# A change to a kernel

A Trainium2 kernel in Tile. Each change is traced through the code before it is run; then its result is given, and at the end why.

## The kernel

This version passes the check below. Parts that the changes do not touch are left out, as marked.

~~~python
import heapq
from contextlib import ExitStack
import numpy as np
import concourse.bass as bass
import concourse.tile as tile
from concourse import mybir
from concourse._compat import with_exitstack
from concourse.masks import make_identity
F32 = mybir.dt.float32
I32 = mybir.dt.int32
AF = mybir.ActivationFunctionType
ALU = mybir.AluOpType
AX = mybir.AxisListType
P = 128
B, S, D = 32, 512, 512
E, I = 8, 2048
CAP = 1024
TC = S // P
DC = D // P
IC = I // P
EPS = 1e-5
FILTER0 = float(np.exp(4.5j * np.arctan(np.log(1e-10))).real)
UNFILLED = float(1 << 20)
def _constants():
    sig = lambda v: 1.0 / (1.0 + np.exp(-v))
    gain = (
        0.4 * (0.9 * 0.5 + 0.1 * sig(0.7))
        + 0.3 * (0.9 * 0.5 + 0.1 * sig(0.8))
        + 0.3 * (0.9 * 0.5 + 0.1 * sig(0.6))
    )
    h = S // 2
    n = np.arange(h, dtype=np.float64)
# ... lines 33 to 39 stand in the diff
            herm[0] = filt3[0].real
            herm[1:] = filt3[k[1:]] + np.conj(filt3[S - k[1:]])
        else:
            herm[:] = filt3[k] + np.conj(filt3[S - k])
        pack = lambda z: np.concatenate([z.real, z.imag], axis=1)
        f, q, i = pack(e), pack(e * herm), pack(e)
        if c == 0:
            alt = 1.0 - 2.0 * (n % 2)
            f[:, P] = i[:, P] = alt
            q[:, P] = alt * filt3[h].real
# ... lines 50 to 57 stand in the diff
    beta = 2 * 1 + 1 - 2 * 1.5
    wave = 1.0 + 0.1 * np.sin(alpha * lam) * np.cos(-2.0 * lam + beta * lam**2)
    wave = wave.reshape(TC, P).T
    f = lambda a: np.ascontiguousarray(a, dtype=np.float32)
    return {"fwd": f(fwd), "fwdq": f(fwdq), "inv": f(inv), "wave": f(wave)}, float(gain)
def _bc(ap, shape):
    return ap.to_broadcast(shape)
@with_exitstack
def tile_xattn_ffn(ctx: ExitStack, tc: tile.TileContext, a: dict, gain: float):
    nc = tc.nc
    n_tok = B * S
    n_slot = E * CAP
    const = ctx.enter_context(tc.tile_pool(name="const", bufs=1))
    dram = ctx.enter_context(tc.tile_pool(name="dram", bufs=1, space=bass.MemoryType.DRAM))
    tokbuf = dram.tile([n_tok, D], F32, name="tokbuf")
# ... lines 73 to 79 left out
    marks = attention_and_routing(tc, a, gain, ident, gamma, beta, tokbuf, meta)
    experts(tc, a, ident, gamma, beta, tokbuf, meta, marks)
class Timeline:
    def __init__(self):
        self.heap, self.count = [], 0
    def at(self, t, f, *args):
        heapq.heappush(self.heap, (t, self.count, f, args))
        self.count += 1
    def steps(self, t, dt, gen):
        def step():
            for _ in gen:
                yield dt
        self.at(t, step)
    def run(self):
        while self.heap:
            t, _, f, args = heapq.heappop(self.heap)
# ... lines 96 to 100 left out
def in_order(tc, first):
    last = {}
# ... lines 103 to 110 left out
        last[ins.engine] = ins.name
def rsqrt(nc, pool, x, n, name, most, tag):
    y = pool.tile([P, n], F32, tag=f"rs_y{tag}", bufs=1 + (tag == "n"), name=f"rs_{name}", padded_shape=[P, most])
    bits = pool.tile([P, n], I32, tag=f"rs_i{tag}", bufs=1 + (tag == "n"), name=f"rsi_{name}", padded_shape=[P, most])
# ... lines 115 to 118 left out
    t = pool.tile([P, n], F32, tag=f"rs_t{tag}", bufs=1 + (tag == "n"), name=f"rst_{name}", padded_shape=[P, most])
    for _ in range(3):
# ... lines 121 to 126 left out
def exp(nc, pool, x, n, name, most):
    tile1 = lambda tag, dt: pool.tile([P, n], dt, tag=tag, name=f"{tag}_{name}", padded_shape=[P, most], bufs=1)
    ki, k, r, e, two = (
        tile1(t, d) for t, d in (("ex_i", I32), ("ex_k", F32), ("ex_r", F32), ("ex_e", F32), ("ex_2", I32))
    )
    nc.vector.tensor_scalar(ki, x, float(1 / np.log(2)), None, ALU.mult)
# ... lines 133 to 135 left out
    hi = 0.693359375
    nc.vector.scalar_tensor_tensor(r, k, -hi, x, ALU.mult, ALU.add)
    yield e
    nc.vector.scalar_tensor_tensor(r, k, float(hi - np.log(2)), r, ALU.mult, ALU.add)
    yield e
    c = 1 / np.cumprod(np.arange(1.0, 10.0))
# ... lines 142 to 146 left out
    nc.vector.tensor_scalar(two, k, float(1 << 23), float(127 << 23), ALU.mult, ALU.add)
    yield e
    nc.vector.scalar_tensor_tensor(e, e, 1.0, two.bitcast(F32), ALU.add, ALU.mult)
    yield e
def attention_and_routing(tc, a, gain, ident, gamma, beta, tokbuf, meta):
    nc = tc.nc
    x_in, ctx_in = a["x"], a["ctx"]
    H = TC // 2
    HS = S // 2
    L = P + 1
    Q = P // DC
# ... lines 158 to 165 stand in the diff
        pool = lambda name, bufs, **kw: es.enter_context(tc.tile_pool(name=name, bufs=bufs, **kw))
        foldp = pool("foldp", 1)
        inp = pool("inp", 1)
        xsp = pool("xsp", 1)
        fwdp = pool("fwdp", 1)
        fp = pool("fp", 1)
# ... lines 172 to 174 left out
        wp = pool("tables", 1)
        yp = pool("yp", 1)
        resp = pool("resp", 2)
        tokp = pool("tokp", 1)
        xzp = pool("xzp", 2)
        nyp = pool("nyp", 2)
        sm = pool("sm", 2)
        dr = pool("dr", 2, space=bass.MemoryType.DRAM)
        ps_f = pool("ps_f", 2, space=bass.MemoryType.PSUM)
        ps_p = pool("ps_p", 2, space=bass.MemoryType.PSUM)
        ps_t = pool("ps_t", 1, space=bass.MemoryType.PSUM)
        ps_s = pool("ps_s", 1, space=bass.MemoryType.PSUM)
# ... lines 187 to 199 stand in the diff
        gate = wp.tile([P, DC, Q], F32, name="gate")
        four = wp.tile([P, E], F32, name="four")
        ones = wp.tile([P, P], F32, name="ones")
        tri = wp.tile([P, P], F32, name="tri")
        iota8 = wp.tile([P, TC, E], F32, name="iota8")
        iota8m = wp.tile([P, TC, E], F32, name="iota8m")
        itok = wp.tile([P, TC], F32, name="itok")
        empty = wp.tile([P, E * CAP // P, 2], I32, name="empty")
        before = [None] * (B + 1)
        def load_weight(n):
            p, tag = {"k": (resp, "r"), "v": (resp, "r"), "q": (tokp, "tok")}[n]
            plain[n] = p.tile([P, DC, D], F32, tag=tag, name=f"w{n}_plain")
            nc.sync.dma_start(plain[n], rows(a[f"w{n}"]))
        def turn_weight(n, h, copy):
            copy(
                wt[n][:, :, h * HS : (h + 1) * HS].rearrange("p c (f j) -> p c f j", j=2),
                plain[n].rearrange("p c (j h f) -> p c h f j", j=2, h=2)[:, :, h],
            )
        def offsets():
            plain = prodp.tile([1, 3, D], F32, tag="pb", name="bias_plain")
            for i, n in enumerate("qkv"):
                nc.scalar.dma_start(plain[:, i, :], a[f"b{n}"])
            yield 7.5
            t = prodp.tile([1, 3, 4, HS], F32, tag="pa", name="bias_blocks")
            for i, n in enumerate("qkv"):
# ... lines 225 to 234 stand in the diff
            nc.vector.memset(ones, 1.0)
            nc.vector.memset(empty[:, :, 0], int(UNFILLED))
            nc.vector.memset(empty[:, :, 1], 0)
            nc.gpsimd.affine_select(
                tri, ones, pattern=[[1, P]], compare_op=ALU.is_gt, fill=0.0, base=0, channel_multiplier=-1
            )
            for t, pattern, by in ((iota8, [[0, TC], [1, E]], 0), (itok, [[P, TC]], 1)):
                nc.gpsimd.iota(
                    t, pattern=pattern, base=0, channel_multiplier=by, allow_small_or_imprecise_dtypes=True
                )
            tt(four, ident[:, 0:E], ident[:, Q : Q + E], ALU.add)
            for c in range(2, DC):
                tt(four, four, ident[:, c * Q : c * Q + E], ALU.add)
            nc.vector.tensor_scalar(iota8m, iota8, float(-E), None, ALU.add)
            before[0] = sm.tile([P, TC + 1, E], F32, tag="before", name="before_0", bufs=2)
            nc.vector.memset(before[0][:, 0, :], 0.0)
        def load_stats(b):
            w[b]["xs"] = xsp.tile([P, TC, D], F32, tag="xs", name=f"xs_{b}")
            nc.sync.dma_start(w[b]["xs"], tok_rows(x_in[b]))
        def stats(b, t0, t1):
            def sums(t):
                if t == 0:
                    w[b]["total"] = sm.tile([P, TC], F32, tag="total", name=f"total_{b}")
                x = w[b]["xs"][:, t, :]
                nc.scalar.activation(x, x, AF.Identity, accum_out=w[b]["total"][:, t : t + 1])
            def squares(t):
                x = w[b]["xs"][:, t, :]
                nc.scalar.activation(
                    x, x, AF.Square, bias=nmean[:, b, t : t + 1], accum_out=vsum[:, b, t : t + 1]
                )
            for t in range(TC):
                at(t0 + 0.62 * t, sums, t)
                at(t1 + 0.72 * t, squares, t)
            at(t0 + 2.6, lambda: nc.scalar.activation(nmean[:, b, :], w[b]["total"], AF.Copy, scale=-1.0 / D))
        def factors(b0, b1):
            n = (b1 - b0) * TC
            most = 8 * TC
            flat = lambda ap: ap[:, b0:b1, :].rearrange("p b t -> p (b t)")
            tile1 = lambda tag: sm.tile([P, n], F32, tag=tag, name=f"{tag}_{b0}", padded_shape=[P, most], bufs=1)
            v, nm = flat(vsum), flat(nmean)
            arg = sm.tile([P, 2 * n], F32, tag="fa", name=f"fa_{b0}", padded_shape=[P, 2 * most], bufs=1)
            nc.vector.tensor_scalar(arg[:, 0:n], v, 1.0 / D, EPS, ALU.mult, ALU.add)
# ... lines 277 to 279 left out
            for r in rsqrt(nc, sm, arg, 2 * n, f"f{b0}", 2 * most, "f"):
# ... lines 281 to 287 left out
            for s in exp(nc, sm, s0, n, f"{b0}", most):
# ... lines 289 to 294 left out
            for _ in range(10):
# ... lines 296 to 303 left out
            shape = [P, b1 - b0, TC]
            tt(fac[:, b0:b1, :], s.rearrange("p (b t) -> p b t", t=TC), _bc(wave.unsqueeze(1), shape), ALU.mult)
            yield
            tt(flat(off), flat(fac), nm, ALU.mult)
            yield
# ... lines 309 to 319 stand in the diff
                x, x, AF.Identity, bias=off[:, b, t : t + 1], scale=fac[:, b, t : t + 1]
            )
        def forward(b, src, table, tag, t):
            def mm(dc):
# ... lines 324 to 339 stand in the diff
            key = "ps", n, c
            blk = lambda: w[b]["blk", c][:, i]
            def mm(ri):
                if ri == 0:
                    w[b][key] = ps_p.tile([P, 2, D], F32, tag="psp", name=f"pp_{n}_{b}_{c}")
                for dc in range(DC):
                    lo = (c * 2 + ri) * P
                    nc.tensor.matmul(
                        w[b][key][:, ri, :], w[b][f][:, dc, lo : lo + P], wt[n][:, dc, :],
                        start=(dc == 0), stop=(dc == DC - 1),
                    )
            def nyquist():
                if "ny" not in w[b]:
                    w[b]["ny"] = nyp.tile([1, 3, D], F32, tag="ny", name=f"ny_{b}", bufs=1)
                nc.scalar.copy(w[b]["ny"][:, i, :], w[b][key][0:1, 1, :])
            def no_imaginary():
                row = w[b][key][0:1, 1, :]
                nc.scalar.activation(row, row, AF.Copy, scale=0.0)
            def halves():
                w[b]["xz", n, c] = xzp.tile([P, 2, HS], F32, tag="xz", name=f"xz_{n}_{b}_{c}")
                nc.scalar.copy(w[b]["xz", n, c][:, ::-1, :], w[b][key][:, :, HS:])
            def block(part, op):
                if ("blk", c) not in w[b]:
                    w[b]["blk", c] = blkp.tile(
                        [P, 3, 4, 2 * (P if c else L)], F32, tag=f"blk{c}", name=f"blk{c}_{b}"
                    )
                tt(blk()[:, part, 0 : 2 * P], w[b][key][:, :, 0:HS], w[b]["xz", n, c], op)
            at(t0, mm, 0)
            at(t1, mm, 1)
            done = t1 + 3.45
# ... lines 370 to 373 left out
            at(t_blk, block, slice(0, 4, 3), ALU.subtract)
            at(t_blk + 0.6, block, slice(1, 3), ALU.add)
        def nyquist_lanes(b, lo, hi, t, t_blk):
            n = hi - lo
            def out():
                w[b]["nyid", lo] = dr.tile([n, D], F32, tag=f"nyid{n}", name=f"nyid_{b}_{lo}")
                nc.sync.dma_start(
                    w[b]["nyid", lo].rearrange("n d -> (n d)").unsqueeze(0),
                    w[b]["ny"][:, lo:hi, :].rearrange("o n d -> o (n d)"),
                )
            def back():
                w[b]["nyi", lo] = nyp.tile([P, n, 2, 2], F32, tag="nyi", name=f"nyi_{b}_{lo}", padded_shape=[P, 3, 2, 2])
                with nc.allow_non_contiguous_dma(reason="one row"):
                    nc.sync.dma_start(
                        w[b]["nyi", lo], w[b]["nyid", lo].rearrange("n (h f j) -> f n h j", h=2, j=2)
                    )
            def offset():
                nc.gpsimd.dma_start(
                    w[b]["blk", 0][0:1, lo:hi, :, 0 : 2 * P], bias[lo:hi].unsqueeze(0), accum_op=ALU.add
                )
            def spread():
                lane = w[b]["nyi", lo]
                b5 = w[b]["blk", 0][:, lo:hi].rearrange("p n (r q) x -> p n r q x", r=2)[:, :, :, :, 2 * P :]
                nc.gpsimd.tensor_copy(b5[:, :, :, 0, :], lane)
                nc.gpsimd.tensor_copy(b5[:, :, 0, 1, :], lane[:, :, 0, :])
                nc.gpsimd.tensor_scalar(b5[:, :, 1, 1, :], lane[:, :, 1, :], -1.0, None, ALU.mult)
            at(t, out)
            at(t + 2.1, back)
            at(t_blk, offset)
            at(t + 4.6, spread)
        def matrix_product(b, c, second):
# ... lines 405 to 418 left out
            for g in range(2):
                for ri in range(2):
# ... lines 421 to 428 left out
                    else:
                        out = ab[ri][:, g].rearrange("p r (k j) -> p r k j", j=2)
# ... lines 431 to 435 left out
            tt(pa[:, :, 0], pa[:, :, 0], pb[:, :, 1], ALU.subtract)
# ... lines 437 to 439 left out
            o = blkp.tile([P, 8 * L], F32, tag="prod", name=f"o_{name}", bufs=2)
# ... lines 441 to 443 left out
            tt(o4[:, :, :, 0], g4[:, 0, :, :, 0], g4[:, 1, :, :, 1], ALU.subtract)
# ... lines 445 to 447 left out
        def components(b, c):
            if c == 0:
                w[b]["y"] = yp.tile([P, 2, 2, D], F32, tag="y", name=f"y_{b}")
            o5 = w[b]["o", c].rearrange("p (r q) (f j) -> p r q j f", r=2, j=2)
            if c == 0:
                lane = w[b]["nyo"] = nyp.tile([P, 2, 2], F32, tag="nyo", name=f"nyo_{b}")
                tt(lane[:, :, 0], o5[:, 0, 0, :, P], o5[:, 0, 1, :, P], ALU.add)
                tt(lane[:, :, 1], o5[:, 1, 0, :, P], o5[:, 1, 1, :, P], ALU.subtract)
                yield
            y5 = w[b]["y"][:, c].rearrange("p r (j h f) -> p r j h f", j=2, h=2)
            main = slice(0, P)
            tt(y5[:, :, :, 0, :], o5[:, :, 0, :, main], o5[:, :, 1, :, main], ALU.add)
            yield
            tt(y5[:, 0, :, 1, :], o5[:, 1, 0, :, main], o5[:, 1, 1, :, main], ALU.subtract)
            tt(y5[:, 1, :, 1, :], o5[:, 0, 1, :, main], o5[:, 0, 0, :, main], ALU.subtract)
            yield
        def nyquist_row(b, t):
# ... lines 465 to 467 left out
            def back():
                with nc.allow_non_contiguous_dma(reason="one row"):
                    marks["row"] = nc.sync.dma_start(
                        w[b]["y"][0:1, 0, 1, :].rearrange("o (g f) -> o g f", f=P),
                        w[b]["nyod"].rearrange("f (o g) -> o g f", o=1),
# ... lines 473 to 528 stand in the diff
            st = sm.tile([P, 6], F32, tag="bnst", name=f"bn_{b}_{t}")
            nc.vector.bn_stats(st, w[b]["r"][:, t, :])
            nc.vector.bn_aggr(w[b]["mv"][:, t, :], st)
        def norms(b):
            mv = w[b]["mv"]
            arg = sm.tile([P, 2, TC], F32, tag="na", name=f"na_{b}")
            nc.vector.tensor_scalar(arg[:, 0, :], mv[:, :, 1], EPS, None, ALU.add)
            yield
            nc.vector.scalar_tensor_tensor(arg[:, 1, :], arg[:, 0, :], EPS, mv[:, :, 1], ALU.mult, ALU.add)
            yield
            for r in rsqrt(nc, sm, arg.rearrange("p a t -> p (a t)"), 2 * TC, f"n{b}", 2 * TC, "n"):
                yield
            r = r.rearrange("p (a t) -> p a t", a=2)
            w[b]["rs"] = r[:, 1, :]
            w[b]["nm"] = nm = sm.tile([P, 2, TC], F32, tag="nb", name=f"nb_{b}")
            nc.vector.scalar_tensor_tensor(
                nm, r, -1.0, _bc(mv[:, :, 0].unsqueeze(1), [P, 2, TC]), ALU.mult, ALU.mult
            )
            yield
            w[b]["one"] = one = sm.tile([P, TC], F32, tag="n1", name=f"n1_{b}")
            marks["norms"] = nc.vector.tensor_scalar(one, r[:, 0, :], 1.0, None, ALU.add)
            yield
        def token(b, t):
            if t == 0:
                w[b]["tok"] = tokp.tile([P, TC, D], F32, tag="tok", name=f"tok_{b}")
            nc.scalar.activation(
                w[b]["tok"][:, t, :], w[b]["r"][:, t, :], AF.Identity,
                bias=w[b]["nm"][:, 1, t : t + 1], scale=w[b]["rs"][:, t : t + 1],
            )
        def result(b, t):
            r = w[b]["r"][:, t, :]
            nc.scalar.activation(
                r, r, AF.Identity, bias=w[b]["nm"][:, 0, t : t + 1], scale=w[b]["one"][:, t : t + 1]
            )
        def store(b, to, n):
            marks[n, b] = nc.sync.dma_start(tok_rows(to[b * S : (b + 1) * S, :]), w[b][n])
        def transposes(b, dc, ts, psum=None):
            if "tokT" not in w[b]:
                w[b]["tokT"] = tokp.tile([P, DC, S], F32, tag="tokT", name=f"tokT_{b}")
            if ("pt", dc) not in w[b]:
                w[b]["pt", dc] = psum() if psum else ps_t.tile([P, S], F32, tag="pst", name=f"pt_{b}_{dc}")
            for t in ts:
                nc.tensor.transpose(
                    w[b]["pt", dc][:, t * P : (t + 1) * P], w[b]["tok"][:, t, dc * P : (dc + 1) * P], ident
                )
        def turned(b, dc, vector=False):
            to, ps = w[b]["tokT"][:, dc, :], w[b]["pt", dc]
# ... lines 576 to 580 left out
        def logits(b):
# ... lines 582 to 587 left out
        def shares(b):
            w[b]["lps"] = w[b]["tokT"][:, 0, :]
            nc.scalar.copy(w[b]["lps"], w[b]["lp"])
        def add_shares(b):
# ... lines 592 to 596 left out
        def choose(b):
            shape = [P, TC, E]
            tile8 = lambda n: sm.tile(shape, F32, tag=n, name=f"{n}_{b}")
            tile1 = lambda n: sm.tile([P, TC], F32, tag=n, name=f"{n}_{b}")
            bc = lambda ap: _bc(ap.unsqueeze(2), shape)
            lg = w[b]["lg"]
            mx = tile1("mx")
            nc.vector.tensor_reduce(mx, lg, AX.X, ALU.max)
            yield
            d = tile8("d")
            tt(d, lg, bc(mx), ALU.subtract)
            ex = tile8("ex")
            nc.scalar.activation(ex, d, AF.Exp)
            d8 = tile8("d8")
            yield
            nc.vector.tensor_scalar(d8, d, 0.0, float(-E), ALU.is_ge, ALU.mult)
            yield
            tt(d8, d8, iota8, ALU.add)
            yield
            w[b]["top"] = top = tile1("top")
            nc.vector.tensor_reduce(top, d8, AX.X, ALU.min)
            yield
            w[b]["hot"] = hot = tile8("hot")
            tt(hot, iota8m, bc(top), ALU.is_equal)
            yield
            for t in range(TC):
                tt(before[b][:, t + 1, :], before[b][:, t, :], hot[:, t, :], ALU.add)
                yield
            w[b]["row"] = row = sm.tile([P, TC, 2], I32, tag="row", name=f"row_{b}")
            nc.vector.tensor_scalar(row[:, :, 0], itok, float(b * S), None, ALU.add)
            yield
            den = tile1("den")
            nc.vector.tensor_reduce(den, ex, AX.X, ALU.add)
            yield
            nc.vector.reciprocal(row.bitcast(F32)[:, :, 1], den)
            yield
            nc.vector.tensor_scalar(top, top, float(E), float(CAP), ALU.add, ALU.mult)
            yield
        def ranks(b):
            w[b]["rk"] = rk = ps_s.tile([P, TC, E], F32, tag="pss", name=f"rk_{b}")
# ... lines 637 to 639 left out
        def place(b):
            hot, top = w[b]["hot"], w[b]["top"]
            tt(hot, w[b]["rk"], hot, ALU.mult)
            yield
            rank = sm.tile([P, TC], F32, tag="rank", name=f"rank_{b}")
            nc.vector.tensor_reduce(rank, hot, AX.X, ALU.add)
            yield
            tt(top, top, rank, ALU.add)
            yield
            nc.vector.tensor_scalar(rank, rank, float(CAP), UNFILLED, ALU.is_ge, ALU.mult)
            yield
            w[b]["slot"] = slot = sm.tile([P, TC], I32, tag="slot", name=f"slot_{b}")
            marks["slot"] = tt(slot, top, rank, ALU.add)
            yield
        def count(b):
            if b + 1 < B:
                before[b + 1] = sm.tile([P, TC + 1, E], F32, tag="before", name=f"before_{b + 1}", bufs=2)
                nc.vector.tensor_copy(before[b + 1][:, 0, :], before[b][:, TC, :])
        def scatter(b):
            for t in range(TC):
                nc.gpsimd.indirect_dma_start(
                    out=meta[t],
                    out_offset=bass.IndirectOffsetOnAxis(ap=w[b]["slot"][:, t : t + 1], axis=0),
                    in_=w[b]["row"][:, t, :],
                    in_offset=None,
                    bounds_check=E * CAP - 1,
                    oob_is_err=False,
                )
        pair = {}
        def two(dc):
            if dc % 2 == 0:
# ... lines 671 to 756 stand in the diff
            nyquist_row(b, o + pt[2] + 0.7)
            steps(o + pt[3], 1.05, matrix_product(b, 1, False))
            steps(o + pt[4], 1.05, matrix_product(b, 1, True))
# ... lines 760 to 825 stand in the diff
P1, P2, P3, P4, P5, P6, P7 = (0, 0), (1, 2), (6, 3), (3, 6), (4, 4), (5, 5), (2, 1)
def sums_a(nc, s):
    tt = nc.vector.tensor_tensor
    tt(s(4), s(2), s(3), ALU.add)
    tt(s(5), s(4), s(0), ALU.subtract)
    tt(s(6), s(1), s(5), ALU.subtract)
    return tt(s(2), s(0), s(2), ALU.subtract)
def sums_b(nc, s):
    tt = nc.vector.tensor_tensor
    tt(s(4), s(1), s(0), ALU.subtract)
    tt(s(5), s(3), s(4), ALU.subtract)
    tt(s(6), s(2), s(5), ALU.subtract)
    tt(s(1), s(3), s(1), ALU.subtract)
def block_product(nc, psum, temp, name, lhs, rhs, k, out=(None,) * 4, then=(None,) * 4):
    tt = nc.vector.tensor_tensor
    def product(n, which):
        to = psum.tile([P, 2, 256], F32, tag="r", name=f"r{n}_{name}")
        a, b = which
        for m in range(2):
            for i in range(k):
                nc.tensor.matmul(to[:, m, :], lhs(a, m, i), rhs(b, i), start=(i == 0), stop=(i == k - 1))
        return to
    tile = lambda tag, **kw: temp.tile([P, 2, 256], F32, tag=tag, name=f"{tag}_{name}", **kw)
    c = list(out)
    def result(i, place, x, y):
        c[i] = place if c[i] is None else c[i]
# ... lines 852 to 854 left out
    p1, u2, u3 = tile("p1"), tile("u2"), tile("u3", bufs=1)
    nc.scalar.copy(p1, product(1, P1))
    p2 = product(2, P2)
    tt(u2, product(6, P6), p1, ALU.add)
    result(0, p1, p2, p1)
# ... lines 860 to 862 left out
    result(3, tile("u4", bufs=1) if c[3] is None else None, p5, u3)
    result(2, u3, product(4, P4), u3)
    result(1, u2, product(3, P3), u2)
    return c
def experts(tc, a, ident, gamma, beta, tokbuf, meta, marks):
    nc = tc.nc
    after = lambda i: tc.issue_after(getattr(i, "ins", i))
    n_tok = B * S
    SC = CAP // P
    H = min(512, CAP)
# ... lines 873 to 875 left out
    with ExitStack() as es:
# ... lines 877 to 923 left out
        for to, src, mid, op in (
            (tid, ms[:, :, :, 0], both[:, :, :, 0], ALU.min),
            (wgt, ms.bitcast(F32)[:, :, :, 1], both.bitcast(F32)[:, :, :, 1], ALU.max),
        ):
# ... lines 928 to 945 left out
        def turn(e, half, toks):
            t = tp.tile([P, 7, 2, N], F32, tag="xt", name=f"xt_{e}_{half}")
            for dc in range(DC):
                pt = ps_x.tile([P, H], F32, tag="psx", name=f"ept_{e}_{half}_{dc}")
# ... lines 950 to 981 left out
        for e in range(E):
            for half in range(CAP // H):
                last = half == CAP // H - 1
# ... lines 985 to 1012 left out
def _build(inputs):
    import concourse.bacc as bacc
    table, gain = _constants()
# ... lines 1016 to 1038 left out
    args["out"] = nc.dram_tensor("out_0", (B * S, D), F32, kind="ExternalOutput").ap()
# ... lines 1040 to 1047 left out
~~~

## The check

Each version is built for the chip and then run in the instruction-level simulator with its race detector on. The run must end, and the outputs must be finite and agree with the reference within bounds. A version can fail by a data race, a semaphore race, a deadlock, NaN or inf, wrong values, a read of memory that it has not written, or a refusal by the build. The simulator fills memory that was never written with NaN and refuses most reads of bytes that still belong to an earlier tile. Tile gives a tile its slot at its first write; tiles of one tag take their slots in the order in which the code first writes them, while other ready work may be reordered; a deadlock over slots is found when the kernel is built.

## Change 1, to the kernel above

~~~diff
--- before.py
+++ after.py
@@ -33,7 +33,9 @@
     filt3 = np.exp(3j * 1.5 * np.arctan(np.log(np.arange(S, dtype=np.float64) + 1e-10)))
     fwd, fwdq, inv = [], [], []
     for c in range(2):
-        k = 2 * np.arange(P, dtype=np.int64) + c
+        k = 2 * np.arange(P, dtype=np.int64) + 1
+        if c == 0:
+            k = np.concatenate([4 * np.arange(P // 2, dtype=np.int64) + 2 * q for q in range(2)])
         e = np.exp(-2j * np.pi / S * ((np.arange(h)[:, None] * k[None, :]) % S))
         herm = np.zeros(P, np.complex128)
         if c == 0:
@@ -50,8 +52,12 @@
         fwd.append(f)
         fwdq.append(q)
         inv.append(i.T * (0.5 * gain * gain / S))
-    fwd, fwdq = (np.stack(a, axis=1) for a in (fwd, fwdq))
-    inv = np.stack([a.reshape(2, P, h) for a in inv]).transpose(2, 0, 1, 3)
+    def parts(even, odd):
+        even = even[0:P].reshape(P, 2, 2, P // 2).transpose(0, 2, 1, 3).reshape(P, 1, 2 * P)
+        return np.concatenate([even, odd.reshape(2, P, 2 * P).transpose(1, 0, 2)], axis=1)
+    fwd, fwdq = (parts(*a) for a in (fwd, fwdq))
+    inv = [a.reshape(2, P, h).transpose(1, 0, 2) for a in inv]
+    inv = np.concatenate([inv[0][:, :, 0:P], inv[1]], axis=2)
     m = np.arange(S, dtype=np.float64)
     lam = m / S
     alpha = float(np.clip(1.0 * (1.0 + 0.5 * (1.5 - 2.0) / 2.0), 0.1, 3.0))
@@ -158,8 +164,8 @@
     first = len(nc.cur_bb.bb.instructions)
     plan = Timeline()
     at, steps = plan.at, plan.steps
-    ROW = 66.1
-    base = [0.0] + [58.2 + ROW * b for b in range(B + 2)]
+    ROW = 61.0
+    base = [0.0] + [53.2 + ROW * b for b in range(B + 2)]
     end = base[B]
     marks = {}
     with ExitStack() as es:
@@ -187,13 +193,12 @@
         tt = nc.vector.tensor_tensor
         tok_rows = lambda ap: ap.rearrange("(t p) d -> p t d", p=P)
         rows = lambda ap: ap.rearrange("(c p) n -> p c n", p=P)
-        places = lambda ap: ap.rearrange("(t p) c f -> p c t f", p=P)
         w = [{} for _ in range(B)]
         nmean, vsum, fac, off = (wp.tile([P, B, TC], F32, name=n) for n in ("nmean", "vsum", "fac", "off"))
         wave = wp.tile([P, TC], F32, name="wave")
-        fwd = fwdp.tile([P, 2, H, 2 * P], F32, name="fwd")
-        fwdq = fwdp.tile([P, 2, H, 2 * P], F32, name="fwdq")
-        inv = wp.tile([P, 2, 2, HS], F32, name="inv")
+        fwd = fwdp.tile([P, 1 + H, 2 * P], F32, name="fwd")
+        fwdq = fwdp.tile([P, 1 + H, 2 * P], F32, name="fwdq")
+        inv = wp.tile([P, 2, P + HS], F32, name="inv")
         wt = {n: wtp.tile([P, DC, D], F32, name=f"w{n}") for n in "kvq"}
         bias = dr.tile([3, 4, HS], F32, name="bias", bufs=1)
         plain = {}
@@ -225,10 +230,10 @@
                 by = S * FILTER0 if n == "q" else S / gain
                 src = plain[:, i, :].rearrange("o (j h f) -> o h f j", h=2, j=2)
                 for k, (h, sign) in enumerate(((0, 1), (0, 1), (1, 1), (1, -1))):
-                    nc.vector.tensor_scalar(
+                    nc.gpsimd.tensor_scalar(
                         t[:, i, k, :].rearrange("o (f j) -> o f j", j=2), src[:, h], sign * by, None, ALU.mult
                     )
-                    yield 0.31
+                    yield 0.5
             nc.sync.dma_start(bias.rearrange("n k x -> (n k x)").unsqueeze(0), t.rearrange("o n k x -> o (n k x)"))
         def small_tables():
             nc.vector.memset(gate, 0.0)
@@ -309,11 +314,17 @@
         def load(b, n, src):
             w[b][n] = inp.tile([P, TC, D], F32, tag=n, name=f"{n}_{b}")
             nc.sync.dma_start(w[b][n], tok_rows(src[b]))
-        def fold(b, n, tag, c):
-            if c == 0:
+        def fold(b, n, tag, i, eng=nc.gpsimd):
+            if i == 0:
                 w[b][tag] = foldp.tile([P, 2, H, D], F32, tag=tag, name=f"{tag}_{b}")
-            src = w[b][n]
-            tt(w[b][tag][:, c], src[:, 0:H, :], src[:, H:TC, :], (ALU.add, ALU.subtract)[c])
+            src, to = w[b][n], w[b][tag]
+            out, l, r, op = (
+                (to[:, 1], src[:, 0:H, :], src[:, H:TC, :], ALU.subtract),
+                (src[:, 0:H, :], src[:, 0:H, :], src[:, H:TC, :], ALU.add),
+                (to[:, 0, 0, :], src[:, 0, :], src[:, 1, :], ALU.add),
+                (to[:, 0, 1, :], src[:, 0, :], src[:, 1, :], ALU.subtract),
+            )[i]
+            eng.tensor_tensor(out, l, r, op)
         def scale(b, t):
             x = w[b]["x"][:, t, :]
             nc.scalar.activation(
@@ -324,16 +335,21 @@
                 if dc == 0:
                     w[b][tag] = fp.tile([P, DC, S], F32, tag=tag, name=f"{tag}_{b}")
                 w[b]["ps", tag, dc] = ps = ps_f.tile([P, S], F32, tag="psf", name=f"ps_{tag}_{b}_{dc}")
-                for c in range(2):
-                    for i in range(H):
-                        nc.tensor.matmul(
-                            ps[:, c * HS : (c + 1) * HS],
-                            w[b][src][:, c, i, dc * P : (dc + 1) * P], table[:, c, i, :],
-                            start=(i == 0), stop=(i == H - 1),
-                        )
+                even = ps[:, 0:HS].rearrange("p (r q f) -> p q r f", r=2, q=2)
+                for i in range(H):
+                    nc.tensor.matmul(
+                        ps[:, HS:], w[b][src][:, 1, i, dc * P : (dc + 1) * P], table[:, 1 + i, :],
+                        start=(i == 0), stop=(i == H - 1),
+                    )
+                for q in range(2):
+                    nc.tensor.matmul(
+                        even[:, q], w[b][src][:, 0, q, dc * P : (dc + 1) * P],
+                        table[:, 0, q * P : (q + 1) * P].rearrange("p (r f) -> p r f", r=2),
+                        start=True, stop=True,
+                    )
             for dc in range(DC):
-                at(t + 1.75 * dc, mm, dc)
-                at(t + 1.75 * (dc + 1) + 0.05, lambda dc=dc: nc.scalar.copy(w[b][tag][:, dc, :], w[b]["ps", tag, dc]))
+                at(t + 1.31 * dc, mm, dc)
+                at(t + 1.31 * (dc + 1) + 0.05, lambda dc=dc: nc.scalar.copy(w[b][tag][:, dc, :], w[b]["ps", tag, dc]))
         def project(b, n, c, t0, t1, t_blk):
             i = "qkv".index(n)
             f = "qf" if n == "q" else "cf"
@@ -473,56 +489,59 @@
                     )
             at(t, out)
             at(t + 2.1, back)
-        def inverse(b, t, c, ps):
+        def inverse_even(b):
+            for q in range(2):
+                w[b]["ps", q] = ps_f.tile([P, D], F32, tag="psf", name=f"even_{b}_{q}")
+            for ri in range(2):
+                for q in range(2):
+                    k = slice(q * P // 2, (q + 1) * P // 2)
+                    nc.tensor.matmul(
+                        w[b]["ps", q], inv[k, ri, 0:P], w[b]["y"][k, 0, ri, :], start=(ri == 0), stop=(ri == 1)
+                    )
+        def second(b):
+            w[b]["r"] = resp.tile([P, TC, D], F32, tag="r", name=f"r_{b}")
+            nc.scalar.copy(w[b]["r"][:, 1, :], w[b]["ps", 1])
+        def even(b, t):
+            r = w[b]["r"]
+            tt(r[:, t, :], w[b]["ps", 0], r[:, 1, :], (ALU.add, ALU.subtract)[t])
+        def inverse_odd(b, t):
+            w[b]["ps", t] = ps = ps_f.tile([P, D], F32, tag="psf", name=f"odd_{b}_{t}")
             for ri in range(2):
                 nc.tensor.matmul(
-                    ps, inv[:, c, ri, t * P : (t + 1) * P], w[b]["y"][:, c, ri, :], start=(ri == 0), stop=(ri == 1)
-                )
-        def residual(b, t0):
-            def mm(t, c):
-                w[b]["ps", t, c] = ps = ps_f.tile([P, D], F32, tag="psf", name=f"att_{b}_{t}_{c}")
-                inverse(b, t, c, ps)
-            def odd(t):
-                w[b]["odd", t] = xzp.tile([P, D], F32, tag="odd", name=f"odd_{b}_{t}", bufs=1)
-                nc.scalar.copy(w[b]["odd", t], w[b]["ps", t, 1])
-            def half(t, h, op):
-                if t == 0 and h == 0:
-                    w[b]["r"] = resp.tile([P, TC, D], F32, tag="r", name=f"r_{b}")
-                tt(w[b]["r"][:, h * H + t, :], w[b]["ps", t, 0], w[b]["odd", t], op)
+                    ps, inv[:, ri, (1 + t) * P : (2 + t) * P], w[b]["y"][:, 1, ri, :], start=(ri == 0), stop=(ri == 1)
+                )
+        def odd(b, t, h, last=False):
+            r = w[b]["r"]
+            part = r[:, (h if last else 0) * H + t, :]
+            tt(r[:, h * H + t, :], part, w[b]["ps", t], (ALU.add, ALU.subtract)[h])
+        def add_input(b):
+            nc.gpsimd.dma_start(w[b]["r"], tok_rows(x_in[b]), accum_op=ALU.add)
+        def residual(b, t_even, t_odd, t_input):
+            at(t_even, inverse_even, b)
+            at(t_even + 1.85, second, b)
+            at(t_even + 2.55, even, b, 0)
+            at(t_even + 3.15, even, b, 1)
             for t in range(H):
-                s = t0 + 3.45 * t
-                at(s, mm, t, 1)
-                at(s + 1.75, mm, t, 0)
-                at(s + 1.8, odd, t)
-                at(s + 3.5, half, t, 0, ALU.add)
-                at(s + 4.1, half, t, 1, ALU.subtract)
-            at(t0 + 8.4, lambda: nc.gpsimd.dma_start(w[b]["r"], tok_rows(x_in[b]), accum_op=ALU.add))
-        def residual_last(b, t_even, t_odd, dt):
-            def even(t):
-                if t == 0:
-                    w[b]["even"] = ps_p.tile([P, 2, D], F32, tag="psp", name=f"even_{b}")
-                inverse(b, t, 0, w[b]["even"][:, t, :])
-            def copy(t, h):
-                if t == 0 and h == 0:
-                    w[b]["r"] = resp.tile([P, TC, D], F32, tag="r", name=f"r_{b}")
-                nc.scalar.copy(w[b]["r"][:, h * H + t, :], w[b]["even"][:, t, :])
-            def odd(t):
-                w[b]["ps", t, 1] = ps = ps_f.tile([P, D], F32, tag="psf", name=f"att_{b}_{t}")
-                inverse(b, t, 1, ps)
-            def add(t, h, op):
-                r = w[b]["r"][:, h * H + t, :]
-                tt(r, r, w[b]["ps", t, 1], op)
+                at(t_odd + 1.75 * t, inverse_odd, b, t)
+                at(t_odd + 1.75 * (t + 1) + 0.1, odd, b, t, 1)
+                at(t_odd + 1.75 * (t + 1) + 0.7, odd, b, t, 0)
+            at(t_input, add_input, b)
+        def residual_last(b, t_even, t_odd):
+            def copy(t):
+                r = w[b]["r"]
+                nc.scalar.copy(r[:, H + t, :], r[:, t, :])
+            at(t_even, inverse_even, b)
+            at(t_even + 1.85, second, b)
             for t in range(H):
-                at(t_even + 1.75 * t, even, t)
-                at(t_even + 1.75 * (t + 1) + 0.1, copy, t, 0)
-                at(t_even + 1.75 * (t + 1) + 0.7, copy, t, 1)
-                at(t_odd + dt * t, odd, t)
-                s = t_odd + dt * (t + 1) + 0.1
-                at(s, add, t, 0, ALU.add)
-                at(s + 0.6, add, t, 1, ALU.subtract)
+                at(t_even + 2.55 + 0.6 * t, even, b, t)
+                at(t_even + 3.2 + 0.7 * t, copy, t)
+                at(t_odd + 1.75 * t, inverse_odd, b, t)
+                s = t_odd + 1.75 * (t + 1) + 0.1
+                at(s, odd, b, t, 0, True)
+                at(s + 0.6, odd, b, t, 1, True)
                 at(s + 1.2, bn, b, t)
                 at(s + 1.9, bn, b, H + t)
-            at(t_even + 4.6, lambda: nc.gpsimd.dma_start(w[b]["r"], tok_rows(x_in[b]), accum_op=ALU.add))
+            at(t_even + 4.7, add_input, b)
         def bn(b, t):
             if "mv" not in w[b]:
                 w[b]["mv"] = sm.tile([P, TC, 2], F32, tag="mv", name=f"mv_{b}")
@@ -671,86 +690,84 @@
                 pair[dc // 2] = ps_p.tile([P, 2, S], F32, tag="psp", name=f"pt_pair_{dc // 2}")
             return pair[dc // 2][:, dc % 2, :]
         at(-8.0, load, 0, "ctx", ctx_in)
-        for c in range(2):
-            at(-7.9 + 0.1 * c, lambda c=c: nc.scalar.dma_start(fwd[:, c], places(a["fwd"])[:, c]))
-        at(-7.7, load_stats, 0)
-        at(-7.6, load_weight, "k")
-        at(-7.5, load, 0, "x", x_in)
-        at(-7.4, load_weight, "v")
+        for lo, hi in ((1, 1 + H), (0, 1)):
+            at(-7.9, lambda lo=lo, hi=hi: nc.scalar.dma_start(fwd[:, lo:hi], a["fwd"][:, lo:hi]))
+        at(-7.7, load_weight, "k")
+        at(-7.6, load_weight, "v")
+        at(-7.5, load_stats, 0)
+        at(-7.4, load, 0, "x", x_in)
         at(-7.3, offsets)
         at(-7.1, lambda: nc.sync.dma_start(wave, a["wave"]))
-        for c in range(2):
-            at(-7.0 + 0.1 * c, lambda c=c: nc.sync.dma_start(fwdq[:, c], places(a["fwdq"])[:, c]))
+        at(-7.0, lambda: nc.sync.dma_start(fwdq, a["fwdq"]))
         at(-6.8, load_weight, "q")
         at(-6.6, small_tables)
-        at(9.8, load_stats, 1)
-        at(9.9, load, 1, "ctx", ctx_in)
-        at(27.8, load, 1, "x", x_in)
-        at(27.9, lambda: nc.sync.dma_start(inv, a["inv"]))
-        at(28.0, lambda: nc.sync.dma_start(gate[:, :, 0:E], rows(a["gate"])))
+        at(14.4, load, 1, "ctx", ctx_in)
+        at(14.6, load_stats, 1)
+        at(24.0, lambda: nc.sync.dma_start(inv, a["inv"]))
+        at(24.1, lambda: nc.sync.dma_start(gate[:, :, 0:E], rows(a["gate"])))
+        at(33.1, load, 1, "x", x_in)
         for t in range(TC):
             at(40.0 + 0.1 * t, lambda t=t: nc.sync.dma_start(meta[t].rearrange("(p c) w -> p c w", p=P), empty))
         for h in range(2):
-            at(4.6 + 1.2 * h, turn_weight, "k", h, nc.vector.tensor_copy)
-            at(11.0 + 1.3 * h, turn_weight, "v", h, nc.scalar.copy)
-            at(18.2 + 1.3 * h, turn_weight, "q", h, nc.scalar.copy)
-        stats(0, 2.1, 4.8)
-        ahead = [(0, 22.0, 25.2), (0, 44.2, 47.0), (0, 57.5, 60.5)]
-        ahead += [(1, 11.0, 14.0), (1, 22.5, 25.4), (1, 47.0, 49.9), (1, 56.0, 60.2)]
+            at(0.6 + 1.3 * h, turn_weight, "k", h, nc.vector.tensor_copy)
+            at(6.0 + 1.3 * h, turn_weight, "v", h, nc.scalar.copy)
+            at(22.0 + 1.3 * h, turn_weight, "q", h, nc.scalar.copy)
+        stats(0, 8.8, 11.6)
+        ahead = [(0, 24.6, 28.0), (0, 40.0, 43.5)]
+        ahead += [(1, 2.0, 5.0), (1, 17.6, 20.6), (1, 28.5, 37.0), (1, 47.0, 55.0)]
         for b in range(2, B):
-            ahead += [(b, 25.6, 43.5)] + [(b, 53.5, 60.2)] * (b < 6)
+            ahead += [(b, 22.7, 36.0)] + [(b, 47.0, 55.0)] * (b < 6)
         for b, (row, t0, t1) in zip(range(1, B), ahead):
             stats(b, base[row] + t0, base[row] + t1)
             if b + 1 < B:
                 at(base[row] + t1 + 3.0, load_stats, b + 1)
-        steps(9.9, 0.21, factors(0, 1))
-        steps(28.3, 0.21, factors(1, 2))
-        steps(base[1] + 6.0, 0.3, factors(2, 4))
-        for b in (4, 8, 16, 24):
-            steps(base[b - 2] + 3.0, 1.15, factors(b, 2 * b if b < 16 else b + 8))
+        steps(15.0, 0.21, factors(0, 1))
+        steps(35.2, 0.19, factors(1, 2))
+        steps(base[1] + 9.4, 0.38, factors(2, 4))
+        for b0, b1 in ((4, 7), (7, 13), (13, 20), (20, 27), (27, B)):
+            steps(base[b0 - 2] + 36.0, 0.6, factors(b0, b1))
         for b in range(B):
             o = base[b]
             last = b == B - 1
             if b == 0:
-                for c in range(2):
-                    at(-2.4 + 1.2 * c, fold, 0, "ctx", "cs", c)
-                    at(25.2 + 1.2 * c, fold, 0, "x", "qs", c)
+                for i in range(4):
+                    at((-3.6, -2.5, -1.4, -0.8)[i], fold, 0, "ctx", "cs", i, nc.vector)
+                    at((29.6, 30.7, 31.8, 32.4)[i], fold, 0, "x", "qs", i, nc.vector)
                 for t in range(TC):
-                    at(21.7 + 0.7 * t, scale, 0, t)
+                    at(26.7 + 0.7 * t, scale, 0, t)
             if b + 1 < B:
-                tx, tc_, tq = {0: (54.6, 33.0, 60.2), 1: (33.0, 39.0, 41.5)}.get(b, (17.8, 24.6, 27.0))
+                tx, tc_, tq, tq2 = {0: (46.0, 26.7, 49.0, 54.6), 1: (36.0, 30.5, 39.2, 44.8)}.get(
+                    b, (10.7, 10.0, 18.5, 31.0)
+                )
                 for t in range(TC):
-                    at(o + tx + 0.73 * t, scale, b + 1, t)
-                for c in range(2):
-                    at(o + tc_ + 1.2 * c, fold, b + 1, "ctx", "cs", c)
-                    at(o + tq + 1.2 * c, fold, b + 1, "x", "qs", c)
+                    at(o + tx + 0.74 * t, scale, b + 1, t)
+                for i in range(4):
+                    at(o + tc_ + (0.0, 2.8, 5.6, 7.0)[i], fold, b + 1, "ctx", "cs", i)
+                    at(o + (tq, tq + 2.8, tq2, tq2 + 1.4)[i], fold, b + 1, "x", "qs", i)
                 if b + 2 < B:
-                    at(o + tc_ + 2.7, load, b + 2, "ctx", ctx_in)
-                    at(o + tq + 2.7, load, b + 2, "x", x_in)
+                    at(o + tc_ + 8.5, load, b + 2, "ctx", ctx_in)
+                    at(o + tq2 + 2.9, load, b + 2, "x", x_in)
             forward(b, "cs", fwd, "cf", o)
             if b == 0:
-                times = {"k0": (9.6, 13.05, 18.2), "v0": (16.5, 20.0, 25.1), "k1": (23.4, 26.9, 31.6)}
-                times |= {"v1": (30.3, 33.8, 38.5), "q0": (44.4, 47.85, 53.0), "q1": (51.3, 54.8, 59.5)}
-                forward(0, "qs", fwdq, "qf", 37.3)
+                times = {"k0": (5.9, 9.35, 14.6), "v0": (12.8, 16.25, 21.5), "k1": (19.7, 23.15, 27.4)}
+                times |= {"v1": (26.6, 30.05, 34.3), "q0": (39.4, 42.85, 48.1), "q1": (46.3, 49.75, 54.0)}
+                forward(0, "qs", fwdq, "qf", 33.6)
             else:
-                times = {"k0": (14.0, 17.45, 22.6), "q0": (21.35, 25.25, 30.4), "v0": (29.1, 33.0, 38.2)}
-                times |= {"k1": (45.2, 48.65, 53.2), "q1": (52.4, 55.85, 67.1), "v1": (59.3, 62.7, 77.3)}
+                times = {"k0": (10.5, 13.95, 19.2), "q0": (17.85, 21.8, 27.0), "v0": (25.65, 29.55, 34.8)}
+                times |= {"k1": (36.6, 43.5, 47.6), "q1": (47.2, 50.65, 54.8), "v1": (54.15, 57.6, 68.2)}
                 if last:
-                    times |= {"v0": (29.1, 33.0, 44.6), "q1": (52.4, 55.85, 60.1), "v1": (59.3, 62.7, 69.9)}
-                forward(b, "qs", fwdq, "qf", o + 7.0)
+                    times |= {"v1": (54.15, 59.4, 64.4)}
+                forward(b, "qs", fwdq, "qf", o + 5.25)
             for n, (t0, t1, tb) in times.items():
                 project(b, n[0], int(n[1]), o + t0, o + t1, o + tb)
-            if last:
-                nyquist_lanes(b, 0, 2, o + 29.4, o + 31.8)
-                nyquist_lanes(b, 2, 3, o + 37.2, o + 46.0)
-                pt = 36.0, 46.5, 55.2, 61.3, 71.2, 79.8
-            elif b == 0:
-                nyquist_lanes(b, 1, 3, o + 24.6, o + 26.6)
-                nyquist_lanes(b, 0, 1, o + 51.9, o + 54.4)
-                pt = 32.9, 58.2, 66.8, 42.0, 68.6, 77.2
+            if b == 0:
+                nyquist_lanes(b, 1, 3, o + 20.9, o + 23.0)
+                nyquist_lanes(b, 0, 1, o + 46.9, o + 49.5)
+                pt = 27.0, 55.5, 64.1, 40.5, 66.0, 74.5
             else:
-                nyquist_lanes(b, 0, 3, o + 37.2, o + 39.6)
-                pt = 46.0, 55.9, 64.2, 68.3, 78.6, 87.0
+                nyquist_lanes(b, 0, 2, o + 26.0, o + 28.4)
+                nyquist_lanes(b, 2, 3, o + 33.6, o + 36.1)
+                pt = (30.7, 41.0, 49.6, 55.9, 65.8, 74.2) if last else (30.7, 46.6, 56.0, 59.5, 69.5, 80.5)
             steps(o + pt[0], 1.05, matrix_product(b, 0, False))
             steps(o + pt[1], 1.05, matrix_product(b, 0, True))
             steps(o + pt[2], 0.6, components(b, 0))
@@ -760,66 +777,66 @@
             steps(o + pt[5], 0.6, components(b, 1))
             o1, o2 = base[b + 1], base[b + 2]
             if not last:
-                residual(b, o1 + 37.5)
+                residual(b, o1 + 34.0, o1 + 40.0, o1 + 46.0)
             if b < B - 2:
                 for t in range(TC):
-                    at(o1 + 65.9 + 0.7 * t, bn, b, t)
-                    at(o2 + (11.1, 12.9, 14.6, 15.3)[t], token, b, t)
-                    at(o2 + 55.5 + 0.72 * t, result, b, t)
-                steps(o1 + 68.8, 0.45, norms(b))
-                at(o2 + 16.3, store, b, tokbuf, "tok")
-                at(o2 + 58.6, store, b, a["out"], "r")
-                for dc, (t0, t1) in enumerate(((20.95, 22.5), (24.85, 25.4), (28.7, 30.4), (32.6, 33.2))):
+                    at(o2 + 1.5 + 0.7 * t, bn, b, t)
+                    at(o2 + 13.7 + 0.74 * t, token, b, t)
+                    at(o2 + 50.4 + 0.74 * t, result, b, t)
+                steps(o2 + 4.4, 0.5, norms(b))
+                at(o2 + 16.8, store, b, tokbuf, "tok")
+                at(o2 + 53.5, store, b, a["out"], "r")
+                for dc, (t0, t1) in enumerate(((17.42, 19.2), (21.35, 22.0), (25.2, 26.8), (29.1, 29.8))):
                     at(o2 + t0, transposes, b, dc, range(TC))
                     at(o2 + t1, turned, b, dc)
-                at(o2 + 36.47, logits, b)
-                at(o2 + 38.0, shares, b)
-                at(o2 + 44.45, add_shares, b)
-                steps(o2 + 45.3, 0.3, choose(b))
-                at(o2 + 50.2, count, b)
+                at(o2 + 32.97, logits, b)
+                at(o2 + 34.1, shares, b)
+                at(o2 + 35.75, add_shares, b)
+                steps(o2 + 36.8, 0.45, choose(b))
+                at(o2 + 44.6, count, b)
                 late = 7.2 * (b == B - 3)
-                at(o2 + 52.1 + late, ranks, b)
-                steps(o2 + 53.3 + late, 0.35, place(b))
-                at(o2 + 55.6 + late, scatter, b)
+                at(o2 + 46.95 + late, ranks, b)
+                steps(o2 + 48.0 + late, 0.35, place(b))
+                at(o2 + 50.0 + late, scatter, b)
             elif b == B - 2:
                 for t in range(TC):
-                    at(end - 8.8 + 0.7 * t, bn, b, t)
-                    at(end + 4.6 + 0.72 * t, token, b, t)
-                    at(end + 17.0 + 0.72 * t, result, b, t)
-                steps(end - 4.6, 0.6, norms(b))
-                at(end + 7.4, store, b, tokbuf, "tok")
-                at(end + 20.0, store, b, a["out"], "r")
+                    at(end + 14.9 + 0.7 * t, bn, b, t)
+                    at(end + 20.8 + 0.72 * t, token, b, t)
+                    at(end + 35.0 + 0.72 * t, result, b, t)
+                steps(end + 17.7, 0.18, norms(b))
+                at(end + 23.7, store, b, tokbuf, "tok")
+                at(end + 38.0, store, b, a["out"], "r")
                 for dc in range(DC):
-                    other = lambda dc=dc: ps_f.tile([P, S], F32, tag="psf", name=f"pt_{B - 2}_{dc}")
-                    at(end + 7.5 + 0.9 * dc, transposes, b, dc, range(TC), other if dc % 2 else None)
-                    at(end + 8.1 + 0.9 * dc, turned, b, dc)
-                at(end + 11.8, logits, b)
-                at(end + 12.5, shares, b)
-                at(end + 13.3, add_shares, b)
-                steps(end + 13.6, 0.45, choose(b))
-                at(end + 18.65, ranks, b)
-                at(end + 20.4, count, b)
-                steps(end + 20.6, 0.35, place(b))
-                at(end + 22.5, scatter, b)
+                    other = lambda dc=dc: ps_p.tile([P, 2, S], F32, tag="psp", name=f"pt_{B - 2}_{dc}")[:, 0, :]
+                    at(end + 23.7 + 0.9 * dc, transposes, b, dc, range(TC), other if dc % 2 else None)
+                    at(end + 24.3 + 0.9 * dc, turned, b, dc)
+                at(end + 27.6, logits, b)
+                at(end + 28.0, shares, b)
+                at(end + 28.6, add_shares, b)
+                steps(end + 29.2, 0.17, choose(b))
+                at(end + 31.2, ranks, b)
+                at(end + 32.2, count, b)
+                steps(end + 32.3, 0.2, place(b))
+                at(end + 33.4, scatter, b)
             else:
-                residual_last(b, end + 0.1, end + 15.1, 1.75)
-                steps(end + 21.7, 0.25, norms(b))
+                residual_last(b, o + 57.6, end + 15.0)
+                steps(end + 21.6, 0.25, norms(b))
                 for t in range(TC):
-                    at(end + 25.6 + 0.72 * t, token, b, t)
-                    at(end + 34.2 + 0.72 * t, result, b, t)
+                    at(end + 25.5 + 0.72 * t, token, b, t)
+                    at(end + 38.5 + 0.72 * t, result, b, t)
                     for dc in range(DC):
-                        at(end + 26.3 + 0.72 * t, transposes, b, dc, (t,), lambda dc=dc: two(dc))
-                at(end + 28.5, store, b, tokbuf, "tok")
-                at(end + 37.1, store, b, a["out"], "r")
+                        at(end + 28.8 + 0.72 * t, transposes, b, dc, (t,), lambda dc=dc: two(dc))
+                at(end + 28.4, store, b, tokbuf, "tok")
+                at(end + 41.4, store, b, a["out"], "r")
                 for dc in range(DC):
-                    at(end + 29.3 + 0.7 * (dc // 2), turned, b, dc, dc % 2 == 1)
-                at(end + 30.8, logits, b)
-                at(end + 31.9, shares, b)
-                at(end + 32.6, add_shares, b)
-                steps(end + 33.0, 0.22, choose(b))
-                at(end + 35.4, ranks, b)
-                steps(end + 36.4, 0.22, place(b))
-                at(end + 37.6, scatter, b)
+                    at(end + 31.8 + 0.7 * (dc // 2), turned, b, dc, dc % 2 == 1)
+                at(end + 33.3, logits, b)
+                at(end + 34.4, shares, b)
+                at(end + 35.1, add_shares, b)
+                steps(end + 35.5, 0.22, choose(b))
+                at(end + 37.9, ranks, b)
+                steps(end + 38.9, 0.22, place(b))
+                at(end + 40.1, scatter, b)
         plan.run()
         in_order(tc, first)
         return marks
~~~

### Trace

1. Hunks in order.
- `_constants`: the even bin list `k` becomes 64 multiples of 4, then 64 of the form 4j+2. `parts` repacks `fwd`/`fwdq` to (128,3,256), and `inv` becomes (128,2,384).
- `ROW`, `base`: the row is 61.0 and `base[1]` is 53.2.
- Tiles: `fwd`, `fwdq` are `[P,3,256]` and `inv` is `[P,2,384]`.
- `offsets`: the multiply moves to GpSimd, step 0.5.
- `fold`: four pieces, one in place in `src`, default engine GpSimd.
- `forward`: odd group, then two single matmuls with a strided PSUM output.
- Inverse: 64-partition contractions into two `psf` banks; `r` is built in place; tag `odd` disappears.
- Schedule: nearly all times move; the transposes of B-2 borrow `psp` instead of `psf`.

2. Table shapes. `even[0:P]` is (128,256), viewed (p,r,q,64), turned to (p,q,r,64), flattened to (128,1,256). Odd gives (128,2,256). Concatenated: (128,3,256), equal to the tile with H=2. `inv[0][:, :, 0:P]` is (128,2,128) and `inv[1]` is (128,2,256), giving 384 = P+HS. The direct DMAs match. The lines of `_build` that declare the DRAM shapes are left out.

3. Forward arithmetic. Let u[n]=x[n]+x[n+256]. For k=4j the kernel e^(-2πi·k·128/512) is 1, so u[n]+u[n+128] is needed. For k=4j+2 it is -1, so u[n]-u[n+128]. `fold` i=1 writes u into `src[:, 0:H, :]`; i=2 and i=3 write `to[:,0,0]` as sum and `to[:,0,1]` as difference. Piece 0 takes the original difference before i=1 overwrites. The Nyquist column is P, that is r=1, q=0, f=0; alt[n+128]=alt[n], so it belongs to the sum. `herm[1:]` still excludes only k=0, since `k[0]` is 0. The values agree.

4. Does the strided output disturb accumulation? `even` is a `p q r f` view; `even[:, q]` covers columns q·64..+63 and 128+q·64..+63, 128 columns, matching the rhs (2,64). The odd half closes its group first. Each even matmul has `start=True`, which clears `has_written` over the 2 KiB bank but not data, as the Trainium skill's PSUM page says. Nothing accumulates afterwards in that bank, so the earlier values survive.

5. Inverse arithmetic. Partitions 0:64 of `y[:,0]` hold k=4j, 64:128 hold k=4j+2. `ps0` is the 128-periodic part, `ps1` the sign-flipping one. `second` puts `ps1` in `r[:,1]`; `even(0)` writes `r[:,0]=ps0+ps1`; `even(1)` writes `r[:,1]=ps0-ps1` in place, last. For the odd part, h=1 first writes `r[:,H+t]=r[:,t]-ps`, then h=0 updates `r[:,t]`. In the last row `copy` fills `H+t` at +3.2 and +3.9, after evens at +2.55 and +3.15; `add_input` follows at +4.7 and later odds add in place. All four slices are written before the accumulating DMA reads them.

6. Row tiles and banks. The q=0 and q=1 matmuls start at partitions 0 and 64, both multiples of 32. Could different row tiles collide in a bank? Each q has its own `psf` tile, and a PSUM tile is padded to a bank, so they write different banks. Both operands of a matmul start on the same partition.

7. `psf` order. `even_b_0`, `even_b_1` fill both slots; consumers run by t_even+3.15, the next request is at t_even+6 (last row end+15). In `forward`, mm2 is at t+2.62 and copy0 at t+1.36. `qs` mm0 at 5.25 takes the slot copied at 3.98. No cycle.

8. `psp` order, middle row lifetimes: k0 10.5–19.8, q0 17.85–27.6, v0 25.65–35.4, k1 36.6–48.2, q1 47.2–55.4, v1 54.15–68.8, next k0 71.5, next q0 78.85. At most two live. Row 0: k0 to 15.2, v0 to 22.1, k1 from 19.7, v1 from 26.6: also two.

9. `fold` and loads. Middle row: `cs` written from o+10.0, last read at o+3.93; `qs` written from 18.5, last read at 9.18. ctx reload at 18.5 follows i=3 at 17.0; x reload at 33.9 follows 32.4. Row 0: scale 46.0–48.2, folds 49.0..56.0, reload 57.5, use at 58.45. Row 1: 36.0–38.2, then 39.2. GpSimd sees only SBUF here.

10. Statistics. `factors(0,1)` at 15.0 follows squares ending at 13.76; `factors(1,2)` at 35.2 follows 30.2; `factors(2,4)` at base1+9.4 follows 7.16. `(4,7)` at base[2]+36 needs b=6, done in row 1; `(7,13)` needs b=12, done in row 4; `(13,20)`, `(20,27)` and `(27,32)` need images finished one or more rows earlier. The largest n is 28, within 32. Does it finish before `scale`? The window is 11.7 at 0.21, or step indices through 55; the old one allowed 56. Part of the generator is left out, so the exact count is unknown; only one exact count would break.

11. Block products. Row 0: `spread` of k,v at 25.5, product at 27.0; q at 51.5, product at 55.5. Middle: q,k `spread` at 30.6, product at 30.7; v at 38.2, second product at 46.6; c=1: q1 55.4 before 59.5, v1 68.8 before 69.5. True products have at least 8.4 before `components`; the passing schedule used 8.3. The smallest `t_blk - done` is 0.65 against 0.8 before; the lines that place `halves` are left out.

12. `y` and `r`. `y_b` is written from o+56.6 after the previous reads at o+41.75; last row 50.2 after 41.75, its `inverse_even` at 57.6 after the row DMA at 52.4; c=1 is done at 74.8, read at 76. `r_{B-1}` at base[B-1]+59.45 follows the store of `r_{B-3}` at +53.5.

13. The tail. `tok` has one slot: `tok_{B-1}` is first written at end+25.5 while transposes of `tok_{B-2}` run to end+26.4. Is that a cycle? ACT's token waits for PE's dc=3 transposes. Those need a `psp` slot, free since v1's block at about end+4, while dc=2 needs `pst`, emptied by `turned` dc=0 at 24.3, ahead of the token. PE therefore needs nothing behind the token; it is a delay, not a cycle. The pair tiles at end+28.8 follow `turned` at 27.0.

14. Routing. Middle: `before` done 40.85, count 44.6, ranks 46.95, slot 49.4, scatter 50.0. B-2: 30.73, ranks 31.2, place 32.3, slot 33.1, scatter 33.4. Last: 37.48, 37.9, slot 39.78, 40.1. Norms have 15.6 steps of room in the last row, the same as before. `bias` is stored at about 6.2, first read at 23.0. Space shrinks.

15. Weighing. No fault is found. The riskiest new access is `tok_{B-1}` over a slot still being read, closed by the `psp` choice in `other` and by `turned` dc=0 at end+24.3. Residual risk lies in the `factors` and `halves` times, whose lines are left out. The forecast is a pass.

Verdict before the run: it passes the check (chance of passing: 84 in 100).

### Result

The version passed the check.

## Why change 1 passed

A near version read memory that it had not written, or went out of bounds:

~~~text
RuntimeError: Attempt to read data for sbuf tensor cs_0_186 (id: 36) accessed memory that's uninitialized
~~~

From that version to this one:

~~~diff
--- before.py
+++ after.py
@@ -732,5 +732,5 @@
             if b == 0:
                 for i in range(4):
-                    at((-2.4, -1.3, -0.2, 0.4)[i], fold, 0, "ctx", "cs", i, nc.vector)
+                    at((-3.6, -2.5, -1.4, -0.8)[i], fold, 0, "ctx", "cs", i, nc.vector)
                     at((29.6, 30.7, 31.8, 32.4)[i], fold, 0, "x", "qs", i, nc.vector)
                 for t in range(TC):
~~~

The place where the near version broke is the first image. `forward(b, "cs", fwd, "cf", o)` with `o` = 0 puts `mm` for dc=0 at 0.0. Its q=1 matmul reads `w[b][src][:, 0, q, ...]`, that is `cs[:, 0, 1]`. Only `fold` with i=3 writes that slice. `Timeline` pops by time, so these times decide the order in which the code issues the instructions.

This version folds at `(-3.6, -2.5, -1.4, -0.8)`, so all four pieces are issued before 0.0. The near version used `(-2.4, -1.3, -0.2, 0.4)`: pieces 0 to 2 come before the matmul, piece 3 after it. The matmul then has no earlier writer of `cs[:, 0, 1]` to wait for, and the simulator reported `cs_0_186` as uninitialized. The message names the tensor; that the slice is `[:, 0, 1]` is likely, from those times.

The rule is in the code and the check: a read is tied only to writes issued before it, and a matmul like this one may not read never-written memory. The kernel before the change had two pieces, at -2.4 and -1.2, both ahead of 0.0. With four pieces the old start of -2.4 no longer leaves room at the near version's spacing.

On a chip. No chip run of this version is shown, and a pass in the simulator leaves that open.

The trace in hindsight. The forecast was right, but the place the near version broke was never tested. Step 9 compared `fold` with its readers for later images ("Row 0: scale 46.0–48.2, folds 49.0..56.0" concerns image 1). It did not set image 0's last `cs` piece at -0.8 against `mm` at 0.0. Step 3 came closest, by fixing which piece fills `to[:,0,1]`. Step 15 chose the `tok_{B-1}` slot as riskiest. Steps 10 and 11 left the `factors` length and the `halves` placement open on left-out lines, and step 2 left the DRAM shapes open; the pass settles these for the simulator only.

To carry over. When a fold is split into more pieces on a hand-timed schedule, check for the first image too that the last piece is issued before the first matmul that reads its slice.
